# A change to a kernel

A Trainium2 kernel in raw Bass. Each change is traced through the code before it is run; then its result is given, and at the end why.

## The inputs

From the reference program:

~~~python
kernel_name = 'mk_decoder_postln_d1_seqx_r2_cdb7c6'
~~~

The reference program's inputs, by name, type and shape:

~~~text
x: float32 [4, 1024, 512]
ctx_1024: float32 [4, 1024, 512]
L0_attn_wq: float32 [512, 512]
L0_attn_bq: float32 [512]
L0_attn_wk: float32 [512, 512]
L0_attn_bk: float32 [512]
L0_attn_wv: float32 [512, 512]
L0_attn_bv: float32 [512]
L0_attn_wo: float32 [512, 512]
L0_attn_bo: float32 [512]
L0_attn_pw1: float32 [3, 256, 512]
L0_attn_pb1: float32 [3, 256]
L0_attn_pw2: float32 [3, 16, 256]
L0_attn_pb2: float32 [3, 16]
L0_attn_sw1: float32 [256, 512]
L0_attn_sb1: float32 [256]
L0_attn_sw2: float32 [3, 256]
L0_attn_sb2: float32 [3]
L0_xattn_W_Q: float32 [16, 512, 32]
L0_xattn_W_K: float32 [16, 512, 32]
L0_xattn_W_V: float32 [16, 512, 32]
L0_xattn_g_w: float32 [512, 512]
L0_xattn_g_b: float32 [512]
L0_xattn_out_w: float32 [512, 512]
L0_xattn_out_b: float32 [512]
L0_ffn_clip_x: float32 [1]
L0_ffn_clip_down: float32 [1]
L0_ffn_w_gate: float32 [1408, 512]
L0_ffn_w_up: float32 [1408, 512]
L0_ffn_w_down: float32 [512, 1408]
~~~

## The kernel

This version passes the check below. Parts that the changes do not touch are left out, as marked.

~~~python
from contextlib import ExitStack
import numpy as np
import concourse.bass as bass
from concourse import mybir
F32 = mybir.dt.float32
F16 = mybir.dt.float16
BF16 = mybir.dt.bfloat16
ALU = mybir.AluOpType
ACT = mybir.ActivationFunctionType
AXX = mybir.AxisListType.X
P = 128
B, L, D, H, HD = 4, 1024, 512, 16, 32
NT = L // P
I = 1408
IT = I // P
XS = 16.0
WS = 1024.0
US = 1.0 / (XS * WS)
# ... lines 19 to 21 left out
LNP = float(np.log(64.0))
MAGIC = 12582912.0
QMAX = 127.0
SWAP = [i ^ 1 for i in range(32)]
class Queue:
    def __init__(self, sem):
        self.sem, self.n, self.items, self.seen = sem, 0, [], {}
    def wait(self, *tokens):
        need = {}
        for t in tokens:
            if t is not None:
                need[id(t[0])] = max(need.get(id(t[0]), (0, None))[0], t[1]), t[0]
        for k, (v, s) in need.items():
            if self.seen.get(k, 0) < v:
                self.seen[k] = v
                self.items.append(("wait", s, v))
    def run(self, fn, *tokens, inc=True):
        self.wait(*tokens)
        self.items.append(("do", fn, inc))
        if inc:
            self.n += 1
        return (self.sem, self.n)
    def dma(self, dsem, fn, *tokens):
        self.wait(*tokens)
        dsem.n += 16
        self.items.append(("dma", fn, dsem.sem))
        return (dsem.sem, dsem.n)
    def emit(self, eng):
        for it in self.items:
            if it[0] == "wait":
                eng.wait_ge(it[1], it[2])
            elif it[0] == "do":
                ins = it[1](eng)
                if it[2]:
                    ins.then_inc(self.sem, 1)
            else:
                it[1](eng).then_inc(it[2], 16)
class DSem:
    def __init__(self, sem):
        self.sem, self.n = sem, 0
    @property
    def last(self):
        return (self.sem, self.n)
class Ring:
    def __init__(self, bufs):
        self.bufs, self.i, self.free = bufs, -1, [[] for _ in bufs]
    def next(self):
        self.i = (self.i + 1) % len(self.bufs)
        return self.i, self.bufs[self.i], self.free[self.i]
    def release(self, i, *tokens):
        self.free[i] = list(tokens)
class Phase:
    def __init__(self, nc, name):
        self.nc, self.name = nc, name
        self.ctx = ExitStack()
        self.pe, self.act, self.dve, self.pool, self.sp = (
            Queue(self.sem(n)) for n in ("pe", "act", "dve", "pool", "sp"))
        self.ndma = 0
    def sem(self, n):
        return self.ctx.enter_context(self.nc.semaphore(f"{self.name}_{n}"))
    def dsem(self):
        self.ndma += 1
        return DSem(self.sem(f"d{self.ndma}"))
    def sb(self, n, shape, dt):
        return self.ctx.enter_context(self.nc.sbuf_tensor(f"{self.name}_{n}", shape, dt))
    def banks(self, n, k, dt=F32):
        return [self.ctx.enter_context(
            self.nc.psum_tensor(f"{self.name}_{n}{i}", [P, 512 if dt == F32 else 1024], dt)) for i in range(k)]
    def close(self, *last):
        self.sp.wait(*last)
        with self.nc.Block() as block:
            block.sync(self.sp.emit)
            block.scalar(self.act.emit)
            block.vector(self.dve.emit)
            block.gpsimd(self.pool.emit)
            block.tensor(self.pe.emit)
        self.ctx.close()
def spread(main, extra):
    done = 0
    for i, step in enumerate(main):
        step()
        upto = (i + 1) * len(extra) // len(main)
        while done < upto:
            extra[done]()
            done += 1
    for step in extra[done:]:
        step()
def timed(main, extra):
    extra = sorted(extra, key=lambda v: v[0])
    for i, step in enumerate(main):
        step()
        while extra and extra[0][0] <= i + 1:
            extra.pop(0)[1]()
    for _, step in extra:
        step()
def steps_of(gen, n):
    return [lambda: next(gen, None)] * n
def split_weight(ph, src, hi, lo, ready, scale):
    th = ph.act.run(lambda e: e.activation(hi, src, ACT.Copy, scale=scale), *ready)
    tl = ph.dve.run(lambda e: e.scalar_tensor_tensor(lo, src, scale, hi, ALU.mult, ALU.subtract), th)
    return th, tl
def norm_stats(ph, y, st, ag, col, ready):
    t = ph.dve.run(lambda e: e.bn_stats(st[:, col, :], y), *ready)
    return ph.dve.run(lambda e: e.bn_aggr(ag[:, col, :], st[:, col, :]), t)
def norm_scale(ph, ag, sd, rs, n, ready):
    t = ph.act.run(lambda e: e.activation(sd[:, 0:n], ag[:, 0:n, 1], ACT.Sqrt, bias=ph.eps[:, 0:1]), *ready)
    return ph.dve.run(lambda e: e.reciprocal(rs[:, 0:n], sd[:, 0:n]), t)
def load(ph, dst, src, *tokens):
    d = ph.dsem()
    return ph.sp.dma(d, lambda e: e.dma_start(dst, src), *tokens)
def set_eps(ph):
    ph.eps = ph.sb("eps", [P, 1], F32)
    ph.eps_t = ph.pool.run(lambda e: e.memset(ph.eps[:, :], EPS))
def attention_phase(nc, A, x1d):
    ph = Phase(nc, "a")
    pe, act, dve, pool, sp = ph.pe, ph.act, ph.dve, ph.pool, ph.sp
    sb = ph.sb
    set_eps(ph)
    stage = Ring([sb(f"stage{i}", [P, L], F32) for i in range(2)])
    xh, xl = sb("xh", [P, 4, L], F16), sb("xl", [P, 4, L], F16)
    Wh = {n: sb(f"{n}h", [P, 4, D], F16) for n in ("wq", "wk", "wv", "wo")}
    Wl = {n: sb(f"{n}l", [P, 4, D], F16) for n in ("wq", "wk", "wv", "wo")}
# ... lines 144 to 147 left out
    b2 = sb("b2", [1, 51], F32)
    bqk = sb("bqk", [P, 8], F32)
    bv, bo = sb("bv", [P, D], F32), sb("bo", [P, D], F32)
    jmask = sb("jmask", [P, 16], F32)
    identb = sb("identb", [P, P], BF16)
# ... lines 153 to 157 left out
    tmp = Ring([sb(f"tmp{i}", [P, 512], F32) for i in range(2)])
# ... lines 159 to 161 left out
    Vl = [sb(f"Vl{i}", [P, NT, D], F16) for i in range(2)]
    Pf = Ring([sb(f"P{i}", [P, 512], F32) for i in range(4)])
    Pr = Ring([(sb(f"Ph{i}", [P, 512], F16), sb(f"Pl{i}", [P, 512], F16)) for i in range(6)])
    Oh, Ol = sb("Oh", [P, 4, L], F16), sb("Ol", [P, 4, L], F16)
    osb = Ring([sb(f"osb{i}", [P, 4, P], F32) for i in range(2)])
# ... lines 167 to 170 left out
    xt = Ring([sb(f"xt{i}", [P, D], F32) for i in range(4)])
    st, ag = sb("st", [P, 4, 6], F32), sb("ag", [P, 4, 2], F32)
    sd, rs = sb("sd", [P, 4], F32), sb("rs", [P, 4], F32)
# ... lines 174 to 179 left out
    gsel, gsc = sb("gsel", [P, 16], F32), sb("gsc", [P, 4], F32)
    qsc, qbi = [sb(f"qsc{i}", [P, 4], F32) for i in range(2)], [sb(f"qbi{i}", [P, 4], F32) for i in range(2)]
    ST, MX, PJ = Ring(ph.banks("st", 3)), Ring(ph.banks("mx", 2)), Ring(ph.banks("pj", 1))
    OB = Ring(ph.banks("o", 2))
    xd = A["xT"]
    d_x = [ph.dsem() for _ in range(2)]
    wst = [Vhf[1][:, 0:4096].bitcast(F32).rearrange("p (a b) -> p a b", b=D),
           Vl[1][:, :, :].rearrange("p a b -> p (a b)").bitcast(F32).rearrange("p (a b) -> p a b", b=D)]
    t_w, t_x, small = {}, {}, []
    d_x = [ph.dsem() for _ in range(2)]
    def load_x(b, k, *tokens):
        i, x, free = stage.next()
        t_x[(b, k)] = (i, x, sp.dma(d_x[i], lambda e: e.dma_start(x[:, :], xd[b, k * P:(k + 1) * P, :]), *free, *tokens))
    def load_w(n, i, *tokens):
        return load(ph, wst[i], A[n].rearrange("(k p) o -> p k o", p=P), *tokens)
    def split_w(n, i, ld):
        t_w[n] = split_weight(ph, wst[i], Wh[n][:, :, :], Wl[n][:, :, :], [ld], WS)
    w1st = [t[:, :, :].rearrange("p a b -> p (a b)").bitcast(F32).rearrange("p (a b) -> p a b", b=L) for t in (Oh, Ol)]
    ld = load_w("wk", 0)
# ... lines 199 to 201 left out
    ld = load_w("wq", 1)
    t_w1 = [load(ph, w1st[i][:, :, c0:c1], A[n].rearrange("(k p) c -> p k c", p=P)[:, 2 * i:2 * i + 2, :])
            for i in range(2) for n, c0, c1 in (("sw1T", 0, 256), ("pw1T", 256, L))]
    for dst, src in ((sw2[:, :, :], A["sw2T"].rearrange("(k p) c -> p k c", p=P)),
                     (pw2[:, :, :], A["pw2T"].rearrange("(k p) c -> p k c", p=P)),
                     (b1[:, :], A["b1"]), (b2[:, :], A["b2"]), (bqk[:, :], A["bqk"]),
                     (bv[:, :], A["bv"].partition_broadcast(P)), (bo[:, :], A["bo"].partition_broadcast(P)),
                     (jmask[:, :], A["c_jmask"]), (identf[:, :], A["c_ident"]), (ones[:, :], A["c_ones"])):
# ... lines 210 to 212 left out
    tm = [load(ph, cm[i][:, 0:P], A[n]) for i, n in enumerate(("c_ident", "c_mqk", "c_mkq"))]
# ... lines 214 to 216 left out
    def split_x(b, k):
        def go():
            i, x, tx = t_x[(b, k)]
            th = act.run(lambda e: e.activation(xh[:, k, :], x[:, :], ACT.Copy, scale=XS), tx, *state["xfree"])
            tr = dve.run(lambda e: e.tensor_reduce(xm[:, k:k + 1], x[:, :], AXX, ALU.add), tx,
                         *state["xmT"].get(b - 1, []))
            tl = dve.run(lambda e: e.scalar_tensor_tensor(
                xl[:, k, :], x[:, :], XS, xh[:, k, :], ALU.mult, ALU.subtract), th)
            stage.release(i, tl)
            state["split"].setdefault(b, []).append(tl)
            state["xm"] = tr
# ... lines 228 to 256 left out
    def policy(b):
# ... lines 258 to 261 left out
        i, pb, free = MX.next()
# ... lines 263 to 269 left out
        p3 = pb[:, 0:16].rearrange("p (c n) -> p c n", n=2)
# ... lines 271 to 278 left out
        i, pb2, free = MX.next()
# ... lines 280 to 314 left out
        i, pb3, free = MX.next()
# ... lines 316 to 337 left out
        i, pb, free = PJ.next()
        tm = yield from mm3(pb[:, :], xh, xl, Wh["wv"], Wl["wv"],
                            [*free, *state["split"][b], *t_w["wv"]],
                            lambda u, v, k: (u[:, k, t * P:(t + 1) * P], v[:, k, :]))
# ... lines 342 to 354 left out
    d_stack = [[[ph.dsem() for _ in range(4)] for _ in range(2)] for _ in range(2)]
# ... lines 356 to 359 left out
        hi, lo = parts[n]
        i, pb, free = PJ.next()
        tm = yield from mm3(pb[:, :], Wh[w], Wl[w], xh, xl, [*free, *state["split"][b], *t_w[w]],
                            lambda p, q, k: (p[:, k, g * P:(g + 1) * P], q[:, k, hf * 512:(hf + 1) * 512]))
        ti, tb, tfree = tmp.next()
# ... lines 365 to 368 left out
        cs = slice(hf * 512, (hf + 1) * 512)
        th = act.run(lambda e: e.activation(hi[:, cs], pb[:, :], ACT.Identity, bias=bi, scale=sc), tm, *dep,
                     *state["qkfree"][n])
        t = act.run(lambda e: e.activation(tb[:, :], pb[:, :], ACT.Identity, bias=bi, scale=sc), *tfree)
        PJ.release(i, t)
        tl = pool.run(lambda e: e.tensor_tensor(lo[:, cs], tb[:, :], hi[:, cs], ALU.subtract), t,
                      *state["qkfree"][n])
# ... lines 376 to 380 left out
        for n, all_, rows in (("k", Ks, "hhl"), ("q", Qs, "hlh")):
# ... lines 382 to 402 left out
            def go():
                i, pb, free = MX.next()
                n = min(512, (qt + 1) * P - hf * 512)
                diag = qt // 4 == hf
                t = pe.run(lambda e: e.matmul(pb[:, 0:n], Qs[s][0:96, j, qt * P:(qt + 1) * P],
                                              Ks[s][0:96, j, hf * 512:hf * 512 + n], start=True, stop=not diag),
                           *free, state["stack"][(u, "k", j)], state["stack"][(u, "q", j)], inc=not diag)
                if diag:
                    t = pe.run(lambda e: e.matmul(pb[:, n - P:n], identb[:, :], mqk[:, :], start=False, stop=True),
                               *tc)
                col = (j * 8 + qt) * 2 + hf
                t = dve.run(lambda e: e.tensor_reduce(nm[:, col:col + 1], pb[:, 0:n], AXX, ALU.max), t,
                            *state["nfree"])
                MX.release(i, t)
                marks.append(t)
            return go
        def finish():
            t = dve.run(lambda e: e.tensor_reduce(
                nm2[:, :], nm[:, :].rearrange("p (a c) -> p a c", c=2), AXX, ALU.max), marks[-1], *state["nfree"])
            i, pb, free = MX.next()
            tm = pe.run(lambda e: e.transpose(pb[0:32, 0:P], nm2[:, :], identf[:, :]), t, *free, *small)
            ta = act.run(lambda e: e.activation(nmT[:, :], pb[0:32, 0:P], ACT.Copy, scale=-1.0, bias=LNP), tm,
                         *([state["neg"][u - 1]] if u else []))
            MX.release(i, ta)
            state["nfree"] = [tm]
            state["neg"][u] = sp.dma(d_neg, lambda e: e.dma_start(Qs[s][96:97, :, :], nmT[:, :]), ta)
# ... lines 429 to 434 left out
    d_neg = ph.dsem()
    held, fresh = [], []
# ... lines 437 to 441 left out
        box = {}
# ... lines 443 to 511 left out
        def step(n):
            def go():
                tick()
                first(*todo[n])
                if len(fresh) > LO:
                    fresh.pop(0)()
                if len(held) > PV:
                    held.pop(0)()
            return go
        return [step(n) for n in range(len(todo))]
    xres = A["x"]
    d_xt = [ph.dsem() for _ in range(4)]
    d_out = [ph.dsem() for _ in range(4)]
    def wo_half(b, qb):
        tiles = []
# ... lines 527 to 552 left out
    def qk(n, order="kq"):
# ... lines 554 to 560 left out
    def at(first, step, fns):
        return [(first + step * i, f) for i, f in enumerate(fns)]
# ... lines 563 to 594 left out
    for _ in range(8):
# ... lines 596 to 599 left out
def retention_phase(nc, A, x1d, x2d, amax):
    ph = Phase(nc, "r")
    pe, act, dve, pool, sp = ph.pe, ph.act, ph.dve, ph.pool, ph.sp
    sb = ph.sb
# ... lines 604 to 610 left out
    qd, kd, gC, blk = (sb(n, [P, 512], F32) for n in ("qd", "kd", "gC", "blk"))
# ... lines 612 to 621 left out
    S = sb("S", [P, NT, D], F32)
# ... lines 623 to 635 left out
    st, ag = sb("st", [P, 4, 6], F32), sb("ag", [P, 4, 2], F32)
    sd, rs = sb("sd", [P, 4], F32), sb("rs", [P, 4], F32)
    PJ, PQ = Ring(ph.banks("pj", 1)), Ring(ph.banks("pq", 1))
    TR = Ring(ph.banks("tr", 1))
# ... lines 640 to 645 left out
        i, w, free = wst.next()
# ... lines 647 to 667 left out
    d_ct = [ph.dsem() for _ in range(2)]
# ... lines 669 to 680 left out
        ci, cs, cfree = cst.next()
# ... lines 682 to 684 left out
    def kv_tile(b, t):
# ... lines 686 to 689 left out
        ci, cs, tl = ctx[(b, t)]
        hi_, (ch, cl), hfree = cth.next()
        th = act.run(lambda e: e.activation(ch[:, :, :], cs[:, :, :], ACT.Copy, scale=XS), tl, *hfree)
# ... lines 693 to 700 left out
        i, pb, free = PJ.next()
        tm = yield from mm3(pb[:, :], ch, cl, Wh["WK"], Wl["WK"], [*free, th, tlo, *t_w["WK"]],
                            lambda u, v, k: (u[:, k, :], v[:, k, :]))
        ai, a, afree = m1.next()
        bi, bb, bfree = m2.next()
        p3 = pb[:, :].rearrange("p (h d) -> p h d", d=HD)
# ... lines 707 to 714 left out
        t2 = dve.run(lambda e: e.tensor_tensor(bp[:, :, :, 1], pp[:, :, :, 0], sn, ALU.mult))
# ... lines 716 to 721 left out
        i, pb2, free = PJ.next()
        tm = yield from mm3(pb2[:, :], ch, cl, Wh["WV"], Wl["WV"], [*free, *t_w["WV"]],
                            lambda u, v, k: (u[:, k, :], v[:, k, :]))
# ... lines 725 to 729 left out
        ri, tr, rfree = TR.next()
# ... lines 731 to 736 left out
        th = act.run(lambda e: e.activation(kTh[:, :, ks], tr3, ACT.Copy), tt, *yfree)
# ... lines 738 to 744 left out
        ri, pb3, free = TR.next()
# ... lines 746 to 751 left out
        dst = S[:, n1, :] if t == 0 else kvm[:, :]
        tq = dve.run(lambda e: e.tensor_tensor(dst, pb3[:, :], blk[:, :], ALU.mult), tm2,
                     *(yfree if t == 0 else state["kvfree"]))
        TR.release(ri, tq)
        if t > 0:
            tq2 = pool.run(lambda e: e.tensor_tensor(S[:, n1, :], S[:, n0, :], gC[:, :], ALU.mult),
                           state["S"][(b, t)], *yfree, *c)
            tq = pool.run(lambda e: e.tensor_tensor(S[:, n1, :], S[:, n1, :], kvm[:, :], ALU.add), tq2, tq)
            state["kvfree"] = [tq]
        state["S"][(b, t + 1)] = tq
    d_xr = [ph.dsem() for _ in range(2)]
    d_yt = [ph.dsem() for _ in range(4)]
    d_out = [ph.dsem() for _ in range(4)]
    def xT_tile(b, hf, k):
        def go():
            r0 = b * L + hf * 512 + k * P
            xi, xr, xfree = xrow.next()
            tl = sp.dma(d_xr[xi], lambda e: e.dma_start(xr[:, :], x1d[r0:r0 + P, :]), *xfree)
            ri, tr, rfree = TR.next()
            for f in range(4):
                tt = pe.run(lambda e, f=f: e.transpose(tr[:, f * P:(f + 1) * P], xr[:, f * P:(f + 1) * P],
                                                       identf[:, :]), tl, *rfree, *c, inc=(f == 3))
            xrow.release(xi, tt)
            tr3 = tr[:, :].rearrange("p (g s) -> p g s", g=4)
            ks = slice(k * P, (k + 1) * P)
            th = act.run(lambda e: e.activation(xTh[:, :, ks], tr3, ACT.Copy, scale=XS), tt, *state["xTfree"])
            tl = dve.run(lambda e: e.scalar_tensor_tensor(xTl[:, :, ks], tr3, XS, xTh[:, :, ks],
                                                          ALU.mult, ALU.subtract), th, *state["xTfree"])
            TR.release(ri, tl)
            state["xT"] = tl
# ... lines 782 to 788 left out
    def group(b, hf, g):
        gs = slice(g * P, (g + 1) * P)
        ts = slice(hf * 512, (hf + 1) * 512)
        box = {}
        def query():
# ... lines 794 to 797 left out
            bi, bb, bfree = q2.next()
            t1 = dve.run(lambda e: e.stream_shuffle(shf[:, :], pb[:, :], SWAP), tm, *state["sfree"])
            t2 = dve.run(lambda e: e.tensor_tensor(a[:, :], pb[:, :], cosQ[:, ts], ALU.mult), *c, *afree)
            PQ.release(i, t2)
            t3 = pool.run(lambda e: e.tensor_tensor(bb[:, :], shf[:, :], sinQ[:, ts], ALU.mult), t1, *c, *bfree)
            state["sfree"] = [t3]
            tq = pool.run(lambda e: e.tensor_tensor(a[:, :], a[:, :], bb[:, :], ALU.add), t3, t2)
# ... lines 805 to 809 left out
            th = act.run(lambda e: e.activation(qh[:, :], a[:, :], ACT.Copy), tq, *state["qhfree"])
            box.update(ai=ai, a=a, th=th, di=di, dq=dq, td=td)
            yield
            tl = dve.run(lambda e: e.tensor_tensor(ql[:, :], a[:, :], qh[:, :], ALU.subtract), th, *state["qhfree"])
# ... lines 814 to 845 left out
        def retain(cc):
# ... lines 847 to 850 left out
            ai, a, ta, _ = box[cc]
            cs = slice(cc * P, (cc + 1) * P)
# ... lines 853 to 865 left out
            if cc == 3:
# ... lines 867 to 869 left out
                late.extend([[0, square], [1, stats], [3, scale], [4, product]])
        def square():
            box["sq"] = act.run(lambda e: e.activation(sq[:, :], box["rb"][:, :], ACT.Square), box["ret"],
                                *state["sqfree"])
        def stats():
            vi, vb, vfree = VB.next()
            for k in range(4):
                cs = slice(k * P, (k + 1) * P)
                tm = pe.run(lambda e, cs=cs: e.matmul(vb[:, cs], sq[:, cs], bones[:, :], start=True, stop=True),
                            box["sq"], *vfree, *c, inc=(k == 3))
            state["sqfree"] = [tm]
            v16 = vb[:, :].rearrange("p (n r) -> p n r", r=32)[:, :, 0]
            t = act.run(lambda e: e.activation(rv[:, 0, :], v16, ACT.Sqrt, bias=ph.eps[:, 0:1]), tm, ph.eps_t,
                        *state["rexfree"])
            VB.release(vi, t)
            t = dve.run(lambda e: e.reciprocal(rv[:, 1, :], rv[:, 0, :]), t)
            box["rex"] = dve.run(lambda e: e.tensor_scalar(
                rex[:, :].rearrange("p (n r) -> p n r", r=32),
                rv[:, 1, :].unsqueeze(2).broadcast_to([P, 16, 32]), XS, None, ALU.mult), t, *state["rexfree"])
        def scale():
            rb = box["rb"]
            vi, vb, vfree = VB.next()
            for k in range(4):
                cs = slice(k * P, (k + 1) * P)
                t = pe.run(lambda e, cs=cs: e.transpose(vb[:, cs], rex[:, cs], identf[:, :]), box["rex"], *vfree,
                           inc=(k == 3))
            state["rexfree"] = [t]
            tg = dve.run(lambda e: e.tensor_tensor(zt[:, :], box["ga"][:, :], vb[:, :], ALU.mult), t, box["gate"],
                         *state["ztfree"])
            VB.release(vi, tg)
            gate.release(box["gi"], tg)
            t = dve.run(lambda e: e.tensor_tensor(zt[:, :], rb[:, :], zt[:, :], ALU.mult), tg)
            RT.release(box["ri"], t)
            box["zt"] = t
        def product():
            th = act.run(lambda e: e.activation(zh[:, g, :], zt[:, :], ACT.Copy), box["zt"], *state["zfree"])
            tz = pool.run(lambda e: e.tensor_tensor(zl[:, g, :], zt[:, :], zh[:, g, :], ALU.subtract), th)
            state["ztfree"] = [tz]
            state["z"].setdefault((b, hf), []).append(tz)
# ... lines 909 to 911 left out
        return steps_of(query(), 4), steps_of(gating(), 3), core
    def out_half(b, hf):
        tiles = []
        def tile(k):
            r0 = b * L + hf * 512 + k * P
            while len(state["z"].get((b, hf), [])) < 4:
                tick()
            yi, y, yfree = yt.next()
            tl = sp.dma(d_yt[yi], lambda e: e.dma_start(y[:, :], x1d[r0:r0 + P, :]), *yfree)
            ty = pool.run(lambda e: e.tensor_tensor(y[:, :], y[:, :], ob[:, :], ALU.add), tl, *c)
            i, pb, free = PJ.next()
            tm = yield from mm3(pb[:, :], zh, zl, Wh["ow"], Wl["ow"], [*free, *state["z"][(b, hf)], *t_w["ow"]],
                                lambda u, v, kk: (u[:, kk, k * P:(k + 1) * P], v[:, kk, :]))
            state["zfree"] = [tm]
            ty = dve.run(lambda e: e.scalar_tensor_tensor(y[:, :], pb[:, :], US, y[:, :], ALU.mult, ALU.add),
                         tm, ty)
            PJ.release(i, ty)
            ts = norm_stats(ph, y[:, :], st, ag, k, [ty])
            tiles.append((yi, y, r0))
            if k == 3:
                tr = norm_scale(ph, ag, sd, rs, 4, [ts, ph.eps_t])
                for kk, (yi2, y2, r2) in enumerate(tiles):
                    tn = dve.run(lambda e, kk=kk, y2=y2: e.tensor_scalar(
                        y2[:, :], y2[:, :], ag[:, kk, 0:1], rs[:, kk:kk + 1], ALU.subtract, ALU.mult), tr)
                    to = sp.dma(d_out[yi2], lambda e, y2=y2, r2=r2: e.dma_start(x2d[r2:r2 + P, :], y2[:, :]), tn)
                    ta = dve.run(lambda e, y2=y2, r2=r2: e.tensor_reduce(
                        amax[:, r2 // P:r2 // P + 1], y2[:, :], AXX, ALU.max, apply_absolute_value=True), tn)
                    yt.release(yi2, to, ta)
        return [f for k in range(4) for f in steps_of(tile(k), 3)]
    def at(first, step, fns):
        return [(first + step * i, f) for i, f in enumerate(fns)]
    def kv(b, hf):
        return [f for t in range(4 * hf, 4 * hf + 4) for f in steps_of(kv_tile(b, t), KV)]
# ... lines 945 to 950 left out
    def made(n, part):
# ... lines 952 to 955 left out
            groups[n] = group(b, hf, n % 4)
        return groups[n][part]
    for f in made(0, 0) + made(0, 1):
        f()
    for h, (b, hf) in enumerate(halves):
        nxt = halves[h + 1] if h + 1 < len(halves) else None
        tiles = kv(*nxt) if nxt else []
        out = out_half(*halves[h - 1]) if h else []
        for g in range(4):
            n = 4 * h + g
            q0, g0 = (3.2, 5.6) if g == 3 else (0.6, 3.6)
            extra = at(q0, 0.8, made(n + 1, 0)[:3]) + at(q0 + 2.6, 0.1, made(n + 1, 0)[3:]) + at(g0, 0.8, made(n + 1, 1))
            mine = tiles[KV * g:KV * g + KV]
            if g == 0:
                extra += at(0.2, 0.48, mine) + at(5.2, 0.48, out[:6])
            elif g == 1:
                extra += at(0.2, 0.48, out[6:]) + at(3.2, 0.48, mine)
            else:
                extra += at(0.4, 0.78, mine)
            if g == 3 and nxt:
                extra += at(0.5, 0.6, [xT_tile(*nxt, k) for k in range(4)])
            main = [(lambda f=f: (tick(), f())) for f in made(n, 2)]
            timed(main, extra)
    for _ in range(8):
        tick()
    for f in out_half(*halves[-1]):
        f()
    ph.close(*[d.last for d in d_out])
def ffn_phase(nc, A, x2d, hd, amax, out):
    ph = Phase(nc, "f")
    pe, act, dve, pool, sp = ph.pe, ph.act, ph.dve, ph.pool, ph.sp
    sb = ph.sb
    set_eps(ph)
    NB, KEEP = B * L // 512, 5
# ... lines 990 to 1005 stand in the diff
    st, ag = sb("st", [P, 4, 6], F32), sb("ag", [P, 4, 2], F32)
# ... lines 1007 to 1055 stand in the diff
    def top(src, k, *ready):
        t = dve.run(lambda e: e.tensor_reduce(scr[:, 10 + k:11 + k], src, AXX, ALU.max), *ready)
        i, pb, free = PJ.next()
        t = pe.run(lambda e: e.transpose(pb[0:1, 0:P], scr[:, 10 + k:11 + k], identf[:, :]), t, *free, *c)
        t = dve.run(lambda e: e.tensor_reduce(one[:, 0:1], pb[0:1, 0:P], AXX, ALU.max), t)
        t = pe.run(lambda e: e.matmul(pb[:, 256:257], ones[0:1, :], one[:, 0:1], start=True, stop=True), t)
        t = dve.run(lambda e: e.scalar_tensor_tensor(
            scr[:, 6 + k:7 + k], scr[:, 4 + k:5 + k], 1.0 / QMAX, pb[:, 256:257], ALU.mult, ALU.mult), t, t_sig)
# ... lines 1064 to 1133 stand in the diff
                    *(x for f in sg.free for x in f))
    for n in range(4):
        t2 = pe.run(lambda e, n=n: e.matmul(pb[:, n * P:(n + 1) * P], ones[:, :], dg[:, n * P:(n + 1) * P],
# ... lines 1137 to 1185 stand in the diff
def build(nc, A, out):
    x1d = nc.dram_tensor("x1_scratch", [B * L, D], F32, kind="Internal").ap()
    x2d = nc.dram_tensor("x2_scratch", [B * L, D], F32, kind="Internal").ap()
    hd = nc.dram_tensor("h_scratch", [3, P, IT, 512], F32, kind="Internal").ap()
    with nc.sbuf_tensor("amax", [P, 32], F32) as amax:
        attention_phase(nc, A, x1d)
        retention_phase(nc, A, x1d, x2d, amax)
        ffn_phase(nc, A, x2d, hd, amax, out)
def constants():
    f = np.float32
    half = HD // 2
    base = (np.arange(0, HD, 2, dtype=f) + f(0.4 * HD)) / f(1.4 * HD)
    power = np.arange(-(L // 2), L - L // 2, dtype=f) / f(512.0)
    scale = base[None, :].astype(np.float64) ** power[:, None].astype(np.float64)
    inv = f(1.0) / (f(10000.0) ** (np.arange(half, dtype=f) / f(half)))
    ang = (np.arange(L, dtype=f)[:, None] * inv[None, :]).astype(np.float64)
    sin, cos = np.sin(ang), np.cos(ang)
    gam = (f(1.0) - np.exp(np.linspace(np.log(1.0 / 32.0), np.log(1.0 / 512.0), H).astype(f))).astype(np.float64)
    up = US * QS
    cq = np.repeat(cos * scale, 2, axis=1).T * up
    sq = np.repeat(sin * scale, 2, axis=1).T * up
    sq[0::2] *= -1
    n = np.arange(P)
    dist = n[None, :] - n[:, None]
    dm = np.where(dist[:, None, :] >= 0, gam[None, :, None] ** np.maximum(dist, 0)[:, None, :], 0.0)
    hp = np.arange(P) // HD
    g = np.arange(4)
    hh = 4 * g[None, :] + hp[:, None]
    blk = (hp[:, None] == hp[None, :]).astype(np.float64)
    neg = -1e30
    return {
        "c_ident": np.eye(P), "c_ones": np.ones((P, P)),
        "c_mqk": np.where(n[None, :] > n[:, None], neg, 0.0),
        "c_mkq": np.where(n[None, :] < n[:, None], neg, 0.0),
        "c_jmask": (np.arange(16)[None, :] % 4 == hp[:, None]),
        "c_cosQ": np.tile(cq, (4, 1)), "c_sinQ": np.tile(sq, (4, 1)),
        "c_cosK": np.repeat(cos / scale, 2, axis=1) * up, "c_sinK": sin / scale * up,
# ... lines 1223 to 1226 left out
        "c_blk": np.tile(blk, (1, 4)), "c_bones": blk / HD,
    }
def kernel(**inputs):
    import concourse.bacc as bacc
    from concourse.bass_utils import run_bass_kernel_spmd
# ... lines 1232 to 1235 left out
    heads = lambda w: c(w.transpose(1, 0, 2).reshape(D, D))
    arrays = {
        "x": c(v["x"].reshape(B * L, D)), "xT": c(v["x"].transpose(0, 2, 1)),
        "ctxT": c(v["ctx_1024"].transpose(0, 2, 1)),
        "wq": c(a("wq").T), "wk": c(a("wk").T), "wv": c(a("wv").T), "wo": c(a("wo").T),
        "sw1T": c(a("sw1").T), "pw1T": c(a("pw1").transpose(2, 0, 1).reshape(D, 768)),
        "sw2T": c(a("sw2").T), "pw2T": c(a("pw2").transpose(0, 2, 1).reshape(768, H)),
        "b1": c(np.concatenate([a("sb1").reshape(2, P), a("pb1").reshape(6, P)]).T),
        "b2": c(np.concatenate([a("sb2"), a("pb2").reshape(48)])[None, :]),
# ... lines 1245 to 1249 left out
        "w_gate": c(v["L0_ffn_w_gate"]), "w_up": c(v["L0_ffn_w_up"]), "w_down": c(v["L0_ffn_w_down"]),
# ... lines 1251 to 1253 left out
    A = {}
    feed = {}
    for n, t in arrays.items():
        feed[f"in_{n}"] = t
        A[n] = nc.dram_tensor(f"in_{n}", t.shape, mybir.dt.from_np(t.dtype), kind="ExternalInput").ap()
    out = nc.dram_tensor("out_0", (B * L, D), F32, kind="ExternalOutput").ap()
    build(nc, A, out)
    res = run_bass_kernel_spmd(nc, [feed], core_ids=[0])
    return np.asarray(res.results[0]["out_0"]).reshape(B, L, D)
~~~

## The check

Each version is built for the chip and then run in the instruction-level simulator with its race detector on. The run must end, and the outputs must be finite and agree with the reference within bounds. A version can fail by a data race, a semaphore race, a deadlock, NaN or inf, wrong values, a read of memory that it has not written, or a refusal by the build. The simulator fills memory that was never written with NaN and refuses most reads of bytes that still belong to an earlier tile.

## Change 1, to the kernel above

~~~diff
--- before.py
+++ after.py
@@ -990,16 +990,16 @@
     wg, wu = sb("wg", [P, 4, I], BF16), sb("wu", [P, 4, I], BF16)
     wd = sb("wd", [P, IT, D], BF16)
     hs = [sb(f"h{i}", [P, IT, 512], F32) for i in range(KEEP)]
-    hq = sb("hq", [P, IT, 512], BF16)
-    sg = Ring([sb(f"sg{i}", [P, 512], F32) for i in range(2)])
+    hqr = Ring([sb(f"hq{i}", [P, IT, 512], BF16) for i in range(2)])
+    sg = Ring([sb(f"sg{i}", [P, 512], F32) for i in range(3)])
     identb, identf, ones = sb("identb", [P, P], BF16), sb("identf", [P, P], F32), sb("ones", [P, P], F32)
-    xr = Ring([sb(f"xr{i}", [P, D], F32) for i in range(4)])
-    xq = Ring([sb(f"xq{i}", [P, D], BF16) for i in range(2)])
+    xr = Ring([sb(f"xr{i}", [P, D], F32) for i in range(8)])
+    xq = Ring([sb(f"xq{i}", [P, D], BF16) for i in range(3)])
     xqT = Ring([sb(f"xqT{i}", [P, 4, 512], BF16) for i in range(2)])
     wm, ws, wr = sb("wm", [P, 32], F32), sb("ws", [P, 32], F32), sb("wr", [P, 32], F32)
     hm = sb("hm", [P, NB * IT], F32)
     one = sb("one", [1, P], F32)
-    cv = sb("cv", [P, 2], F32)
+    cv, magic = sb("cv", [P, 2], F32), sb("magic", [P, 1], F32)
     scr = sb("scr", [P, 16], F32)
     sdr = sb("sdr", [P, D], F32)
     gsc, usc = sb("gsc", [P, IT], F32), sb("usc", [P, IT], F32)
@@ -1007,49 +1007,85 @@
     sd, rs = sb("sd", [P, 4], F32), sb("rs", [P, 4], F32)
     PJ = Ring(ph.banks("pj", 6))
     TRb = Ring([b[:, 0:512] for b in ph.banks("tr", 2, BF16)])
+    def at(first, step, fns):
+        return [(first + step * i, f) for i, f in enumerate(fns)]
+    d_xr = [ph.dsem() for _ in range(8)]
+    rows = {}
+    def load_x(blk, k):
+        r0 = blk * 512 + k * P
+        ri, r, rfree = xr.next()
+        rows[(blk, k)] = ri, r, r0, sp.dma(d_xr[ri], lambda e: e.dma_start(r[:, :], x2d[r0:r0 + P, :]), *rfree)
     c = [load(ph, identf[:, :], A["c_ident"]), load(ph, ones[:, :], A["c_ones"]),
          load(ph, cv[:, 0:1], A["clip_x"].partition_broadcast(P)),
          load(ph, cv[:, 1:2], A["clip_down"].partition_broadcast(P))]
+    for k in range(4):
+        load_x(0, k)
+    stg = {"w_gate": hs[0], "w_up": hs[1],
+           "w_down": flat(hs[2])[:, 0:4 * I].rearrange("p (t c) -> p t c", c=I)}
+    ldw = {}
+    for it in range(IT):
+        for n in ("w_gate", "w_up"):
+            ldw[(n, it)] = load(ph, stg[n][:, it, :], A[n][it * P:(it + 1) * P, :])
+    for n in range(4):
+        ldw[("w_down", n)] = load(ph, stg["w_down"][:, n, :], A["w_down"][n * P:(n + 1) * P, :])
     ti = dve.run(lambda e: e.tensor_copy(identb[:, :], identf[:, :]), c[0])
-    def quant(src, tmpbuf, dst, r, ready, wfree=()):
-        t = dve.run(lambda e: e.tensor_scalar(tmpbuf, src, r, QMAX, ALU.mult, ALU.min), *ready)
-        t = dve.run(lambda e: e.tensor_scalar(tmpbuf, tmpbuf, -QMAX - 1.0, MAGIC, ALU.max, ALU.add), t)
-        return act.run(lambda e: e.activation(dst, tmpbuf, ACT.Copy, bias=-MAGIC), t, *wfree)
-    def weight(name, buf, buf2, rows, cols, dst, col0, dstT):
-        src = A[name].rearrange("(t p) c -> p t c", p=P)
-        nt, nc_ = rows // P, cols // P
-        stg = flat(buf)[:, 0:nt * cols].rearrange("p (t c) -> p t c", c=cols)
-        q = buf2[:, 0:nt * cols].rearrange("p (t c) -> p t c", c=cols)
-        ld = load(ph, stg, src)
-        cs = slice(col0, col0 + nt)
-        t = dve.run(lambda e: e.tensor_reduce(wm[:, cs], stg, AXX, ALU.max, apply_absolute_value=True), ld)
-        t = dve.run(lambda e: e.tensor_scalar(ws[:, cs], wm[:, cs], 1.0 / QMAX, None, ALU.mult), t)
-        t = dve.run(lambda e: e.reciprocal(wr[:, cs], ws[:, cs]), t)
-        toks = []
-        for n in range(nt):
-            tq = quant(stg[:, n, :], stg[:, n, :], q[:, n, :], wr[:, col0 + n:col0 + n + 1], [t])
-            for k0 in range(0, nc_, 4):
-                kn = min(4, nc_ - k0)
-                i, pb, free = TRb.next()
-                for k in range(kn):
-                    tt = pe.run(lambda e, n=n, k=k, k0=k0, pb=pb: e.transpose(
-                        pb[:, k * P:(k + 1) * P], q[:, n, (k0 + k) * P:(k0 + k + 1) * P], identb[:, :]),
-                        tq, ti, *free, inc=(k == kn - 1))
-                eng = dve if (n + k0) % 2 else act
-                src3 = pb[:, 0:kn * P].rearrange("p (k o) -> p k o", o=P)
-                d3 = dst[:, k0:k0 + kn, n * P:(n + 1) * P]
-                if (n + k0 // 4) % 2:
-                    tt = dve.run(lambda e, a=d3, s=src3: e.tensor_copy(a, s), tt)
-                else:
-                    tt = act.run(lambda e, a=d3, s=src3: e.activation(a, s, ACT.Copy), tt)
-                TRb.release(i, tt)
-                toks.append(tt)
-        return toks
-    hqs = [hq, sb("hq2", [P, IT, 512], BF16)]
-    t_g = weight("w_gate", hs[0], flat(hqs[0]), I, D, wg, 0, True)
-    t_u = weight("w_up", hs[1], flat(hqs[1]), I, D, wu, IT, True)
-    t_d = weight("w_down", hs[2], flat(hs[3]).bitcast(BF16), D, I, wd, 2 * IT, True)
-    wait_w = {0: t_g, 1: t_u, 2: t_d, 3: t_d}
+    tmg = dve.run(lambda e: e.memset(magic[:, :], MAGIC))
+    def quant(src, dst, r, ready):
+        t = act.run(lambda e: e.activation(src, src, ACT.Identity, bias=magic[:, 0:1], scale=r), *ready, tmg)
+        yield
+        t = dve.run(lambda e: e.tensor_scalar(src, src, MAGIC - QMAX - 1.0, MAGIC + QMAX, ALU.max, ALU.min), t)
+        yield
+        d, wfree = dst()
+        return act.run(lambda e: e.activation(d, src, ACT.Copy, bias=-MAGIC), t, *wfree)
+    flip = [0]
+    def turned(src, n, r, dst, ready, wfree=()):
+        box = []
+        def target():
+            box[:] = xq.next()
+            return box[1][:, 0:n * P], box[2]
+        tq = yield from quant(src, target, r, ready)
+        qi, q = box[0], box[1]
+        yield
+        i, pb, free = TRb.next()
+        for f in range(n):
+            tt = pe.run(lambda e, f=f: e.transpose(pb[:, f * P:(f + 1) * P], q[:, f * P:(f + 1) * P], identb[:, :]),
+                        tq, ti, *free, inc=(f == n - 1))
+        xq.release(qi, tt)
+        yield
+        p3 = pb[:, 0:n * P].rearrange("p (f t) -> p f t", f=n)
+        flip[0] ^= 1
+        if flip[0]:
+            t = act.run(lambda e: e.activation(dst, p3, ACT.Copy), tt, *wfree)
+        else:
+            t = dve.run(lambda e: e.tensor_copy(dst, p3), tt, *wfree)
+        TRb.release(i, t)
+        return tq, t
+    def row_scale(src, col, ready):
+        t = dve.run(lambda e: e.tensor_reduce(wm[:, col:col + 1], src, AXX, ALU.max, apply_absolute_value=True), ready)
+        t = dve.run(lambda e: e.tensor_scalar(ws[:, col:col + 1], wm[:, col:col + 1], 1.0 / QMAX, None, ALU.mult), t)
+        return dve.run(lambda e: e.reciprocal(wr[:, col:col + 1], ws[:, col:col + 1]), t)
+    wready = {}
+    def weight(it, n, w, c0):
+        src = stg[n][:, it, :]
+        t = row_scale(src, c0 + it, ldw[(n, it)])
+        yield
+        tq, t2 = yield from turned(src, 4, wr[:, c0 + it:c0 + it + 1], w[:, :, it * P:(it + 1) * P], [t])
+        wready.setdefault(it, []).append(t2)
+        stgfree[n].append(tq)
+    stgfree = {"w_gate": [], "w_up": [], "w_down": []}
+    dready = []
+    def weight_down(n, c0):
+        src = stg["w_down"][:, n, :]
+        cn = min(4, IT - c0)
+        if c0 == 0:
+            box["down"] = row_scale(src, 2 * IT + n, ldw[("w_down", n)])
+        t = box["down"]
+        yield
+        tq, t2 = yield from turned(src[:, c0 * P:(c0 + cn) * P], cn, wr[:, 2 * IT + n:2 * IT + n + 1],
+                                   wd[:, c0:c0 + cn, n * P:(n + 1) * P], [t])
+        dready.append(t2)
+        stgfree["w_down"].append(tq)
+    box = {}
     t = act.run(lambda e: e.activation(scr[:, 0:2], cv[:, :], ACT.Exp, scale=-1.0), *c)
     t = dve.run(lambda e: e.tensor_scalar(scr[:, 2:4], scr[:, 0:2], 1.0, None, ALU.add), t)
     t_sig = dve.run(lambda e: e.reciprocal(scr[:, 4:6], scr[:, 2:4]), t)
@@ -1064,70 +1100,105 @@
         PJ.release(i, t)
         return dve.run(lambda e: e.reciprocal(scr[:, 8 + k:9 + k], scr[:, 6 + k:7 + k]), t)
     t_sx = top(amax[:, :], 0)
-    t = dve.run(lambda e: e.tensor_scalar(gsc[:, :], ws[:, 0:IT], scr[:, 6:7], None, ALU.mult), t_sx)
-    t_sc = dve.run(lambda e: e.tensor_scalar(usc[:, :], ws[:, IT:2 * IT], scr[:, 6:7], None, ALU.mult), t)
-    d_xr = [ph.dsem() for _ in range(4)]
-    d_h = ph.dsem()
-    hring = Ring([hs[KEEP - 1], hs[KEEP - 2]])
-    place = {}
-    hready = {}
-    order = list(range(NB))
-    spill = order[:NB - KEEP]
+    xts = {}
+    def prep_x(blk, k):
+        if (blk, k) not in rows:
+            load_x(blk, k)
+        yield
+        if k == 0:
+            xts[blk] = [*xqT.next(), []]
+        ri, r, _, tl = rows.pop((blk, k))
+        _, xT, xfree, toks = xts[blk]
+        tq, t = yield from turned(r[:, :], 4, scr[:, 8:9], xT[:, :, k * P:(k + 1) * P], [tl, t_sx], xfree)
+        xr.release(ri, tq)
+        toks.append(t)
     d_sp = [ph.dsem() for _ in range(2)]
-    spilled = {}
-    for n, blk in enumerate(order):
-        xi, xT, xfree = xqT.next()
-        for k in range(4):
-            r0 = blk * 512 + k * P
-            ri, r, rfree = xr.next()
-            tl = sp.dma(d_xr[ri], lambda e, r=r, r0=r0: e.dma_start(r[:, :], x2d[r0:r0 + P, :]), *rfree)
-            qi, q, qfree = xq.next()
-            tq = quant(r[:, :], r[:, :], q[:, :], scr[:, 8:9], [tl, t_sx], qfree)
-            xr.release(ri, tq)
-            i, pb, free = TRb.next()
-            for f in range(4):
-                tt = pe.run(lambda e, f=f, q=q, pb=pb: e.transpose(
-                    pb[:, f * P:(f + 1) * P], q[:, f * P:(f + 1) * P], identb[:, :]), tq, *free, inc=(f == 3))
-            xq.release(qi, tt)
-            tx = act.run(lambda e, pb=pb, xT=xT, k=k: e.activation(
-                xT[:, :, k * P:(k + 1) * P], pb[:, 0:512].rearrange("p (f t) -> p f t", f=4), ACT.Copy), tt, *xfree)
-            TRb.release(i, tx)
-        if blk in spill:
-            bi = (n % 2) + KEEP - 2
-        else:
-            bi = n - len(spill)
+    spill = list(range(NB - KEEP))
+    spilled, place, tmax = {}, {}, []
+    def block(blk):
+        bi = KEEP - 2 + blk % 2 if blk in spill else blk - len(spill)
         hbuf = hs[bi]
-        prev = [spilled[m] for m in spilled if place[m] == bi] + list(wait_w.get(bi, []))
+        prev = [spilled[m] for m in spilled if place[m] == bi]
+        prev += [stgfree[n][-1] for i, n in enumerate(("w_gate", "w_up", "w_down")) if i == bi]
         place[blk] = bi
-        hts = []
-        for it in range(IT):
+        xi, xT, _, tx = xts[blk]
+        held = []
+        def products(it):
             i, pg, free = PJ.next()
             i2, pu, free2 = PJ.next()
-            for dst, w, fr, tw, ii in ((pg, wg, free, t_g, 0), (pu, wu, free2, t_u, 1)):
+            for dst, w, fr, ii in ((pg, wg, free, 0), (pu, wu, free2, 1)):
                 for k in range(4):
-                    tm = pe.run(lambda e, dst=dst, w=w, k=k, it=it, xT=xT: e.matmul(
+                    tm = pe.run(lambda e, dst=dst, w=w, k=k: e.matmul(
                         dst[:, :], w[:, k, it * P:(it + 1) * P], xT[:, k, :], start=(k == 0), stop=(k == 3)),
-                        tx, *fr, *tw, inc=(k == 3))
+                        *tx, *fr, *wready[it], inc=(k == 3))
                 if ii == 0:
                     tg = tm
+            if it == IT - 1:
+                xqT.release(xi, tm)
+            held.append((it, i, pg, i2, pu, tg, tm))
+        def gated():
+            it, i, pg, i2, pu, tg, tm = held.pop(0)
             si, s, sfree = sg.next()
-            ta = act.run(lambda e, s=s, pg=pg, it=it: e.activation(
-                s[:, :], pg[:, :], ACT.Silu, scale=gsc[:, it:it + 1]), tg, t_sc, *sfree)
+            if blk == 0:
+                t = dve.run(lambda e: e.tensor_tensor(gsc[:, it:it + 1], ws[:, it:it + 1], scr[:, 6:7], ALU.mult), t_sx)
+                tsc = dve.run(lambda e: e.tensor_tensor(
+                    usc[:, it:it + 1], ws[:, IT + it:IT + it + 1], scr[:, 6:7], ALU.mult), t)
+                wready[it].append(tsc)
+            tsc = wready[it][-1]
+            ta = act.run(lambda e: e.activation(s[:, :], pg[:, :], ACT.Silu, scale=gsc[:, it:it + 1]), tg, tsc, *sfree)
             PJ.release(i, ta)
-            th = dve.run(lambda e, s=s, pu=pu, it=it, hbuf=hbuf: e.scalar_tensor_tensor(
+            th = dve.run(lambda e: e.scalar_tensor_tensor(
                 hbuf[:, it, :], pu[:, :], usc[:, it:it + 1], s[:, :], ALU.mult, ALU.mult), tm, ta, *prev)
             PJ.release(i2, th)
             sg.release(si, th)
-            tmx = dve.run(lambda e, it=it, blk=blk, hbuf=hbuf: e.tensor_reduce(
+            made.append((it, th))
+            if len(made) > 1:
+                peak()
+        def peak():
+            it, th = made.pop(0)
+            tmx = dve.run(lambda e: e.tensor_reduce(
                 hm[:, blk * IT + it:blk * IT + it + 1], hbuf[:, it, :], AXX, ALU.max, apply_absolute_value=True), th)
-        xqT.release(xi, tm)
-        hready[blk] = th
-        if blk in spill:
-            spilled[blk] = sp.dma(d_sp[n % 2], lambda e, blk=blk, hbuf=hbuf: e.dma_start(hd[blk], hbuf[:, :, :]), th, tmx)
-    t_sh = top(hm[:, :], 1, tmx)
+            tmax[:] = [tmx]
+            if it == IT - 1 and blk in spill:
+                spilled[blk] = sp.dma(d_sp[blk % 2], lambda e: e.dma_start(hd[blk], hbuf[:, :, :]), th, tmx)
+        made = []
+        def step(it):
+            def go():
+                products(it)
+                if len(held) > LAG:
+                    gated()
+            return go
+        return [step(it) for it in range(IT)], [gated] * LAG + [peak]
+    def staged(first, gap, step, gens, n):
+        return [v for i, g in enumerate(gens) for v in at(first + step * i, gap, steps_of(g, n))]
+    LAG = 2
+    for f in [v[1] for v in sorted(staged(0, 1, 1, [weight(0, "w_gate", wg, 0), weight(0, "w_up", wu, IT)]
+                                          + [prep_x(0, k) for k in range(4)]
+                                          + [weight(1, "w_gate", wg, 0), weight(1, "w_up", wu, IT)], 6),
+                                   key=lambda v: v[0])]:
+        f()
+    after = []
+    for blk in range(NB):
+        extra = at(1.1, 1, after)
+        if blk + 1 < NB:
+            extra += at(-1, 0, [lambda k=k, blk=blk: load_x(blk + 1, k) for k in range(4)])
+            extra += staged(4.0 if blk else 5.0, 0.9, 0.8, [prep_x(blk + 1, k) for k in range(4)], 6)
+        if blk == 0:
+            extra += staged(-0.6, 0.45, 0.5, [weight(it, *v) for it in range(2, IT)
+                                              for v in (("w_gate", wg, 0), ("w_up", wu, IT))], 6)
+        if 1 <= blk <= 2:
+            extra += staged(0.3, 0.9, 1.6, [weight_down(n, c0) for n in (2 * blk - 2, 2 * blk - 1)
+                                            for c0 in range(0, IT, 4)], 6)
+        if blk == NB - 1:
+            extra += [(2, lambda: [load_x(len(spill), k) for k in range(4)])]
+        main, after = block(blk)
+        timed(main, extra)
+    for f in after:
+        f()
+    t_sh = top(hm[:, :], 1, *tmax)
     i, pb, free = PJ.next()
     dg = sg.bufs[0]
-    t = tmx
+    t = None
     for n in range(4):
         t = dve.run(lambda e, n=n: e.tensor_scalar(dg[:, n * P:(n + 1) * P], identf[:, :],
                                                    ws[:, 2 * IT + n:2 * IT + n + 1], None, ALU.mult), t, *c,
@@ -1137,49 +1208,74 @@
                                             start=True, stop=True), t, *free, inc=(n == 3))
     t_sd = dve.run(lambda e: e.tensor_scalar(sdr[:, :], pb[:, :], scr[:, 7:8], None, ALU.mult), t2, t_sh)
     PJ.release(i, t_sd)
-    second = [b for b in order if b not in spill] + spill
-    hqr = Ring(hqs)
-    hqr.release(0, *t_g)
-    hqr.release(1, *t_u)
-    d_back = [ph.dsem() for _ in range(len(spill))]
-    d_out = [ph.dsem() for _ in range(4)]
-    back = {}
-    kept = [b for b in order if b not in spill]
-    for n, blk in enumerate(second):
-        hbuf = hs[place[blk]] if blk in kept else hs[kept.index(kept[second.index(blk) - KEEP])]
+    sg.release(0, t2)
+    kept = list(range(len(spill), NB))
+    second = kept + spill
+    d_back = [ph.dsem() for _ in spill]
+    d_out = [ph.dsem() for _ in range(8)]
+    back, hqt = {}, {}
+    def requant(n):
+        if n >= NB:
+            return []
+        blk = second[n]
+        hbuf = hs[place[blk]] if blk in kept else hs[place[kept[n - KEEP]]]
         ready = [t_sh] if blk in kept else [t_sh, back[blk]]
         qi, q, qfree = hqr.next()
-        for lo in range(0, IT, 4):
-            tq = quant(hbuf[:, lo:lo + 4, :] if lo + 4 <= IT else hbuf[:, lo:IT, :],
-                       hbuf[:, lo:min(lo + 4, IT), :], q[:, lo:min(lo + 4, IT), :], scr[:, 9:10], ready, qfree)
-        if n < len(spill):
-            blk2 = spill[n]
-            back[blk2] = sp.dma(d_back[n], lambda e, blk2=blk2, hbuf=hbuf: e.dma_start(hbuf[:, :, :], hd[blk2]),
-                                tq, spilled[blk2])
-        tiles = []
-        for k in range(4):
-            r0 = blk * 512 + k * P
-            ri, y, rfree = xr.next()
-            tl = sp.dma(d_xr[ri], lambda e, y=y, r0=r0: e.dma_start(y[:, :], x2d[r0:r0 + P, :]), *rfree)
+        toks = {}
+        hqt[n] = qi, q, toks
+        def part(lo, hi):
+            toks[lo] = yield from quant(hbuf[:, lo:hi, :], lambda: (q[:, lo:hi, :], qfree), scr[:, 9:10], ready)
+            if hi == IT and n < len(spill):
+                b2 = spill[n]
+                back[b2] = sp.dma(d_back[n], lambda e: e.dma_start(hbuf[:, :, :], hd[b2]), *toks.values(), spilled[b2])
+        return [part(lo, min(lo + 2, IT)) for lo in range(0, IT, 2)]
+    def down(n):
+        blk = second[n]
+        qi, q, toks = hqt[n]
+        held, tiles = [], []
+        def product(k):
             i, pb, free = PJ.next()
             for it in range(IT):
-                tm = pe.run(lambda e, it=it, k=k, q=q, pb=pb: e.matmul(
+                tm = pe.run(lambda e, it=it: e.matmul(
                     pb[:, :], q[:, it, k * P:(k + 1) * P], wd[:, it, :], start=(it == 0), stop=(it == IT - 1)),
-                    tq, *free, *t_d, inc=(it == IT - 1))
+                    toks[it - it % 2], *free, *dready, inc=(it == IT - 1))
+            if k == 3:
+                hqr.release(qi, tm)
+            held.append((k, i, pb, tm))
+        def residual():
+            k, i, pb, tm = held.pop(0)
+            ri, y, r0, tl = rows.pop((blk, k))
             si, s, sfree = sg.next()
-            t = dve.run(lambda e, s=s, pb=pb: e.tensor_tensor(s[:, :], pb[:, :], sdr[:, :], ALU.mult), tm, t_sd, *sfree)
+            t = dve.run(lambda e: e.tensor_tensor(s[:, :], pb[:, :], sdr[:, :], ALU.mult), tm, t_sd, *sfree)
             PJ.release(i, t)
-            ty = pool.run(lambda e, y=y, s=s: e.tensor_tensor(y[:, :], y[:, :], s[:, :], ALU.add), t, tl)
+            ty = pool.run(lambda e: e.tensor_tensor(y[:, :], y[:, :], s[:, :], ALU.add), t, tl)
             sg.release(si, ty)
-            ts = norm_stats(ph, y[:, :], st, ag, k, [ty])
-            tiles.append((ri, y, r0))
-        hqr.release(qi, tm)
-        tr = norm_scale(ph, ag, sd, rs, 4, [ts, ph.eps_t])
-        for k, (ri, y, r0) in enumerate(tiles):
-            tn = dve.run(lambda e, k=k, y=y: e.tensor_scalar(
-                y[:, :], y[:, :], ag[:, k, 0:1], rs[:, k:k + 1], ALU.subtract, ALU.mult), tr)
-            to = sp.dma(d_out[ri], lambda e, y=y, r0=r0: e.dma_start(out[r0:r0 + P, :], y[:, :]), tn)
-            xr.release(ri, to)
+            tiles.append((ri, y, r0, ty))
+        def stats(k):
+            tiles[k] += (norm_stats(ph, tiles[k][1][:, :], st, ag, k, [tiles[k][3]]),)
+        def finish():
+            tr = norm_scale(ph, ag, sd, rs, 4, [tiles[3][4], ph.eps_t])
+            for k, (ri, y, r0, _, _) in enumerate(tiles):
+                tn = dve.run(lambda e, k=k, y=y: e.tensor_scalar(
+                    y[:, :], y[:, :], ag[:, k, 0:1], rs[:, k:k + 1], ALU.subtract, ALU.mult), tr)
+                to = sp.dma(d_out[ri], lambda e, y=y, r0=r0: e.dma_start(out[r0:r0 + P, :], y[:, :]), tn)
+                xr.release(ri, to)
+            if n + 2 < NB:
+                for k in range(4):
+                    load_x(second[n + 2], k)
+        return [lambda: product(0), lambda: product(1), residual, lambda: product(2), residual, lambda: stats(0),
+                lambda: product(3), residual, lambda: stats(1)], [lambda: stats(2), residual, lambda: stats(3), finish]
+    for f in [v[1] for v in sorted(staged(0, 1, 1, requant(0), 3), key=lambda v: v[0])]:
+        f()
+    for k in range(4):
+        load_x(second[1], k)
+    tail = []
+    for n in range(NB):
+        main, after = down(n)
+        timed(main, at(0.5, 1.5, tail) + staged(0.6, 0.8, 1.2, requant(n + 1), 3))
+        tail = after
+    for f in tail:
+        f()
     ph.close(*[d.last for d in d_out])
 def flat(h):
     return h[:, :, :].rearrange("p a b -> p (a b)")
~~~

### Trace

1. The diff, hunk by hunk.
 - Buffers: `hq` and `hq2` become ring `hqr`. `sg` goes from 2 to 3, `xr` from 4 to 8, `xq` from 2 to 3, and `magic` is new.
 - Weights: `load_x`, per-tile loads into `stg` (hs[0], hs[1], hs[2]), and generators `quant`, `turned`, `weight`, `weight_down`. These touch TRb (2 banks), `xq`, wg/wu/wd, and tokens in `wready`, `stgfree`, `dready`.
 - First pass: `prep_x` and `block`, with `products`/`gated`/`peak` delayed by `LAG = 2` over PJ (6 banks), mostly placed by `timed`.
 - Second pass: `requant` and `down`, over `hqr`, PJ, `xr`, `d_back` and `d_out[8]`.

2. Does it still fit in SBUF? Bytes per partition:
 - hs 112640; wg, wu and wd 33792; two hq 22528; sg 6144; xr 16384; xq 3072; xqT 8192. Sum 202752.
 - identb, identf and ones 1280; wm/ws/wr 384; hm 352; one 512; cv, magic and scr 76; sdr 2048; gsc/usc 88; st/ag/sd/rs 160; eps 4; amax 128. Sum 5032.
 - Total 207784, against about 208 KiB = 212992. About 5200 bytes are left, enough for rounding of the small tensors. Semaphores: 5 + 8 + 4 + 26 + 2 + 3 + 8 = 56.

3. Do the generators finish in the steps given? `weight` yields once, `quant` twice, `turned` twice: five yields, so `steps_of(..., 6)` reaches the end. `prep_x` and `weight_down` are the same. A `requant` part has two yields and 3 steps. All finish. Emit-time closures hold generator or function locals, or default arguments such as `f=f`, so late binding does no harm.

4. New operands: `e.activation(src, src, ACT.Identity, bias=magic[:, 0:1], scale=r)` takes [P,1] pointers, which ScalarE accepts. `tmg` is waited on. The `tensor_scalar` max/min uses immediates. These are legal.

5. Is each weight tile waited for by its matmul? `products(it)` waits on `*wready[it]`, read when the step is recorded. The append `wready.setdefault(it, []).append(t2)` comes at the generator's sixth step.
 Block 0 uses `staged(-0.6, 0.45, 0.5, ...)` for it = 2..10, gate then up. Sixth-step times:
 - gate it=2: -0.6 + 2.25 = 1.65.
 - up it=2: -0.1 + 2.25 = 2.15.
 - middle, it=6: gate 5.65, up 6.15. Last, it=10: gate 9.65, up 10.15.
 `timed` calls `step()` and then runs extras with `extra[0][0] <= i + 1`. Before the step with i=2, only extras up to 2 have run. So `products(2)` is recorded with gate's token at 1.65 in the list, but without up's at 2.15.

6. Does something else order up's copy before the matmul? The copy writes `w[:, :, it * P:(it + 1) * P]` of wu on ACT or DVE, and is recorded after `products(2)`. Up's transposes are recorded at -0.1 + 1.8 = 1.7, so they precede the matmuls on PE, but the copy follows the transposes on another engine. The matmul waits on `*tx` (block 0's x, earlier), on earlier releases of its PJ banks, and on gate's copy, which precedes up's. None reaches the later copy. On ACT or DVE that copy even sits behind `gated()` for it=0, which runs in the same step as `products(2)`. PE reads wu columns 256:384 with no wait on the writer, and the same holds for every it from 2 to 10. This is an unordered write and read of SBUF.

7. Are the six PJ banks released before reuse? `top(amax[:, :], 0)` takes bank 0, so it=0 takes 1,2; it=1 takes 3,4; it=2 takes 5,0, after which `gated` releases 1,2. Inside a block this closes. At the block edge, it=9 holds banks 1,2 and it=10 holds 3,4, unreleased. Block 1: `products(0)` takes 5,0, released by gated(8). `after` is placed `at(1.1, 1, after)`, and 1.1 is not <= 1, so `products(1)` runs first and takes banks 1,2 with the old free list from it=6.

8. Could another token cover that reuse? Block 1's `tx` comes from `prep_x(1)`, recorded by the end of block 0, before the Silu of it=9 is queued. `wready[1]` is from block 0. The banks are then rewritten by PE while ACT reads `pg` and DVE reads `pu` of it=9, with nothing between. The Trainium skill's PSUM page says two engines on one bank and quadrant at once raise a collision and are not arbitrated. This is a second race, at every block edge.

9. Remaining places, briefly. The hs reuse: blk 2 and 6 take hs[3], 7 takes hs[4], and `spilled[...]` exists by then, since `after` of block b runs inside block b+1. blk 3, 4 and 5 take hs[0..2] with `stgfree[n][-1]`, complete by block 2. Second pass: `down` holds at most two PJ banks at a time and releases each in `residual`, so six suffice.

10. Weighing. The wu race is met first, in block 0 at it=2. The PSUM bank reuse follows at the start of block 1. Stale or unwritten wu bytes could also show as NaN or wrong numbers, but the missing order holds on every schedule and the race detector is on. Forecast: a data race, first on wu between the up copy and the matmul that reads it.

Verdict before the run: it fails with a data race (chance of passing: 4 in 100).

### Result

The version read memory that it had not written, or went out of bounds.

~~~text
RuntimeError: Attempt to read data for sbuf tensor f_wu (id: 170) accessed memory that's potentially conflicting with
  - r_WQh (line 86, 
~~~

## Trying a fix

Steps 5 and 6 found it: the refused read of f_wu is the matmul taking up's tile; r_WQh names the older owner of those bytes. Deleting turned's yield records up's copy at it - 0.3 instead of it + 0.15. Step 7's block edge is mended too.

~~~diff
--- before.py
+++ after.py
@@ -1052,5 +1052,4 @@
                         tq, ti, *free, inc=(f == n - 1))
         xq.release(qi, tt)
-        yield
         p3 = pb[:, 0:n * P].rearrange("p (f t) -> p f t", f=n)
         flip[0] ^= 1
@@ -1180,8 +1179,8 @@
     after = []
     for blk in range(NB):
-        extra = at(1.1, 1, after)
+        extra = at(0.6, 1, after)
         if blk + 1 < NB:
             extra += at(-1, 0, [lambda k=k, blk=blk: load_x(blk + 1, k) for k in range(4)])
-            extra += staged(4.0 if blk else 5.0, 0.9, 0.8, [prep_x(blk + 1, k) for k in range(4)], 6)
+            extra += staged(4.0 if blk else 5.0, 0.9 if blk else 0.45, 0.8, [prep_x(blk + 1, k) for k in range(4)], 6)
         if blk == 0:
             extra += staged(-0.6, 0.45, 0.5, [weight(it, *v) for it in range(2, IT)
~~~

Each up copy now precedes its products call. Taking and releasing a TRb bank in one step also closes reuse between interleaved prep_x and weight streams. Start 0.6 gates it=9 and it=10 before their PJ banks return; gap 0.45 in block 0 stops xq being retaken unreleased. No space or semaphore is added, and waits still name earlier work. Some other race could remain hidden, but the rings recount cleanly. Chance of passing: 85 in 100.

The patched version passed the check.

The check passes, so no missing order shows in the simulated run; the patched version was not run on a chip. It cures the fault: both tokens stand in `wready[it]` before `products(it)`. It gives up the gap between a tile's transposes and its copy in every `turned` call, `prep_x` and `weight_down` included. The 0.6 and 0.45 hunks were not tested alone. `Ring.next` still hands out unreleased slots unnoticed, a place to guard.

## Why change 1 failed

The deciding rule is the code's: `products(it)` unpacks `*wready[it]` when it is recorded, and a token not yet recorded cannot be waited for. The earlier kernel recorded all weight copies first and waited on the whole lists through `*tw`. A chip would be harmed too: engines synchronise only through semaphores, as the Trainium skill's architecture page states, and no wait covers up's copy.

The trace in hindsight. Steps 5 and 6 reached the cause; step 10 forecast the wrong kind of failure. It noted "Stale or unwritten wu bytes" yet assumed the race detector would speak first. These were the first f-phase reads of columns nothing in the phase had yet written, and step 6 had placed the copy behind `gated()` of it=0, so a read of another tensor's bytes could come first.

The second fault, in steps 7 and 8, recounts correctly, and banks 3,4 are hit likewise by `products(2)`, since the second `gated` stands at 2.1. In the patched version the two calls stand at 0.6 and 1.6. Step 9's "at most two PJ banks" holds only within one `down` call: at a block edge the last `residual` waits until 2.0, so three banks are held, still within six.

No step tried TRb under `prep_x`. In block 0 one tile holds its bank from 8.6 to 9.5, weights take banks at 8.7 and 9.2, and rotation hands the 9.2 one the bank still held. In blocks 1 and 2, beside `weight_down`, the tile at 9.2 gets the bank held from 8.4 to 9.3. Without the `yield` no bank is held between steps. Ring `xq` has the like fault in block 0: the tile that takes a slot at 8.5 gets the one held from 7.7 to 8.6. The gap of 0.45 there releases each slot before its turn returns. No run separated these faults.

To carry over. When waits come from a token list filled by interleaved generators, compute for each consumer whether every producer's final step is recorded before the list is unpacked, and whether rotating slots are released before their next turn. Where the missed write is the first one to those bytes, expect the unwritten-read check to be able to fire before the race detector.
